# A change to a kernel

A Trainium2 kernel in raw Bass. Each change is traced through the code before it is run; then its result is given, and at the end why.

## The inputs

From the reference program:

~~~python
kernel_name = 'mk_cond_resid_d2_seqx_r2_c74ad0'
~~~

The reference program's inputs, by name, type and shape:

~~~text
x: float32 [16, 512, 512]
itok_B_0_8: int32 [16]
itok_B_0_7: int32 [16]
L0_cond_W1: float32 [10, 512, 128]
L0_cond_b1: float32 [10, 128]
L0_cond_W2: float32 [10, 128, 512]
L0_cond_b2: float32 [10, 512]
L0_cond_gamma: float32 [10, 512]
L0_cond_beta: float32 [10, 512]
L1_cond_W1: float32 [512, 2048]
L1_cond_b1: float32 [2048]
L1_cond_W2: float32 [2048, 384]
L1_cond_b2: float32 [384]
L1_cond_We: float32 [8, 2048, 128]
L1_cond_be: float32 [8, 128]
~~~

## The kernel

This version passes the check below. Parts that the changes do not touch are left out, as marked.

~~~python
import numpy as np
import concourse.bass as bass
from concourse import mybir
P = 128
class Pair:
    def __init__(self, index):
        self.index = index
    def batch(self, b):
        return self.index * 2 + b
    def count(self, per_pair, extra):
        return self.index * per_pair + extra
    def front(self, per_pair, extra):
        return (self.index - 1) * per_pair + extra
def build(nc, xT, x, lang, expert, a_w1, a_b1, a_w2, a_b2, a_gamma, a_beta,
# ... lines 15 to 18 left out
    BATCHES, TOK, D = x.shape
    HID = m_b1.shape[0] * m_b1.shape[1]
# ... lines 21 to 23 left out
    KC = D // P
    TT = TOK // P
    HC = HID // P
    GROUPS = HC // 2
    WIDE = PART + SHARED + PART
    A11, A12, S4, A22, S1, S2, S3 = range(7)
    B11, B21, B22, T4, T1, T2, T3 = range(7)
    C11, C12, C22, C21 = range(4)
    place = [384]
    def sb(name, shape, dt=f32, over=None):
        size = 4
        for n in shape[1:]:
            size *= n
        at = place[0] if over is None else homes[over]
        if over is None:
            place[0] += (size + 31) // 32 * 32
        homes[name] = at
        return nc.alloc_sbuf_tensor_at(name, shape, dt, offset=at)
    homes = {}
    HI, LO = 0, 1
    w1 = sb("w1", [P, 2, 2, 7, 2 * P], f32r)
# ... lines 45 to 47 left out
    bo = sb("bo", [P, 7, 2, 2, TOK], f32r)
    bo_raw = sb("bo_raw", [P, 7, 2, 2, TOK], f32, "bo")
    g = sb("g", [P, 2, 2, 2, 2, TOK], f32r)
    g_raw = sb("g_raw", [P, 2, 2, 2, 2, TOK], f32, "g")
# ... lines 52 to 64 left out
    m_bias = sb("m_bias", [P, 2, D])
    a21 = sb("a21", [P, 2, 2 * P])
    ident = sb("ident", [P, P])
    m_b1_sb = sb("m_b1_sb", [P, HC])
    mean_var = sb("mean_var", [P, 2, TT, 2])
    var_eps = sb("var_eps", [P, 2 * TT])
    rstd = sb("rstd", [P, 2 * TT])
    stats = sb("stats", [P, 6])
# ... lines 73 to 79 stand in the diff
    w2_kept = nc.dram_tensor("w2_kept", [GROUPS, P, 2, 2, SHARED], f32r, kind="Internal").ap()
    up_a, up_b, up_c = (nc.alloc_psum_tensor(f"up_{n}", [P, TOK], f32) for n in "abc")
    down = [nc.alloc_psum_tensor(f"down{t}", [P, D], f32) for t in range(TT)]
    aux = nc.alloc_psum_tensor("aux", [P, TOK], f32)
    def sem(name):
        return nc.alloc_semaphore(name)
    def sems(name, n):
        return [sem(f"{name}{j}") for j in range(n)]
    in_w1, in_w2, in_w1raw = sems("in_w1_", 2), sems("in_w2_", 2), sems("in_w1raw_", 2)
# ... lines 89 to 91 left out
    in_x = [sems(f"in_x{b}_", TT) for b in range(2)]
    in_aw = [sems(f"in_aw{b}_", 2) for b in range(2)]
    in_b1, in_vec, in_gamma, in_mb = (sems(n, 2) for n in ("in_b1_", "in_vec", "in_gamma", "in_mb"))
    in_const = sem("in_const")
    out_done = [sems(f"out_done{b}_", TT) for b in range(2)]
    pe_p = [None, *sems("pe_p", 8)[1:]]
    pe_h, pe_y = sems("pe_h", 2), sems("pe_y", 2)
    pe_a1, pe_a2 = sem("pe_a1"), sem("pe_a2")
    pe_tr = sems("pe_tr", 2)
    act_s1, act_gelu, act_ghi = sem("act_s1"), sem("act_gelu"), sem("act_ghi")
    act_xhi, act_h0, act_h0hi = sem("act_xhi"), sem("act_h0"), sem("act_h0hi")
    act_b12, act_bhi, act_thi = sem("act_b12"), sem("act_bhi"), sem("act_thi")
    act_w1hi, act_w2hi = sem("act_w1hi"), sem("act_w2hi")
    dve_q, dve_u2, dve_c12, dve_c22, dve_c21 = (sem(n) for n in ("dve_q", "dve_u2", "dve_c12", "dve_c22", "dve_c21"))
    dve_glo, dve_xlo, dve_h0lo, dve_blo, dve_t = (sem(n) for n in ("dve_glo", "dve_xlo", "dve_h0lo", "dve_blo", "dve_t"))
    dve_u, dve_st, dve_mv, dve_var, dve_gm, dve_x1 = (
        sem(n) for n in ("dve_u", "dve_st", "dve_mv", "dve_var", "dve_gm", "dve_x1"))
    dve_out = sems("dve_out", 2)
    dve_w1, dve_w2 = sem("dve_w1"), sem("dve_w2")
# ... lines 111 to 117 stand in the diff
    def raw(ap):
        return ap.bitcast(f32)
    def xT_tile(m, b, k):
        return (g[:, b, k % 2, k // 2], g_raw[:, b, k % 2, k // 2]) if m is first else (xTs[:, k % 2], xTs_raw[:, k % 2])
    def aw_tile(m, b, n):
        return (xTs[:, n], xTs_raw[:, n]) if m is first and b == 1 else (aw[:, n], aw_raw[:, n])
    def h0_tile(m, b):
# ... lines 125 to 132 stand in the diff
        return resid[:, 1, n, :] if m is first and b == 1 else vecs[:, n, :]
    B2, GAMMA, BETA = range(3)
    def before(i):
        return pairs[i.index - 1]
# ... lines 137 to 141 left out
    def slots_free(eng, i, b, k):
        if k >= 2:
            group_done(eng, i, b, k - 2)
        elif i is not first:
            group_done(eng, before(i), b, k - 2 + GROUPS)
    ADAPTER_UP = {0: (0, 0), 1: (0, 2), 2: (1, 0), 3: (1, 2)}
# ... lines 148 to 154 stand in the diff
        return eng.matmul(bank, a_lo, b_hi, start=False, stop=closes, skip_group_check=True)
    def product(eng, bank, k, of_w, of_x, opens, closes):
        for c in range(2):
            s = slice(c * P, (c + 1) * P)
            last = three_passes(eng, bank[:, :], w1[:, k % 2, HI, of_w, s], w1[:, k % 2, LO, of_w, s],
# ... lines 160 to 183 stand in the diff
            eng.wait_ge(dve_c12, i.count(GROUPS, k))
# ... lines 185 to 217 stand in the diff
            eng.wait_ge(dve_w2, k + 1)
        else:
            eng.wait_ge(dve_w2, GROUPS)
            eng.wait_ge(in_w2[k % 2], pr.count(8 * GROUPS, 16 * (k // 2 + 1)))
        eng.wait_ge(pool_e[b], pr.count(GROUPS, k + 1))
        cols = slice(b * PART, b * PART + D)
        for h in range(2):
            tile = (C11, C21)[h] if b == 0 else (C12, C22)[h]
            eng.wait_ge(dve_glo, pr.count(4 * GROUPS, 4 * k + tile + 1))
            for t in range(TT):
# ... lines 228 to 233 left out
                last = three_passes(eng, down[t][:, :], g[:, b, k % 2, h, HI, s], g[:, b, k % 2, h, LO, s],
# ... lines 235 to 240 left out
    def pe_adapter_up(eng, m, b, k, bank=aux):
# ... lines 242 to 261 left out
    def pe_first_up(eng, b, bank):
        eng.wait_ge(in_aw[b][0], 16)
        wt = aw_tile(first, b, 0)[1]
        for k in range(KC):
            eng.wait_ge(in_xT[b][k], 16)
            eng.matmul(bank[:, :], wt[:, LO, k * P:(k + 1) * P], xT_tile(first, b, k)[1][:, LO, :],
# ... lines 268 to 285 stand in the diff
        eng.matmul(bank[:, :], h0_tile(first, b)[1][:, LO, s], aw_tile(first, b, 1)[1][:, LO, :],
                   start=False, stop=True, skip_group_check=True).then_inc(pe_a2, 1)
    def pe_transpose(eng, m, b, c, bank=aux):
        for t in range(TT):
            last = eng.transpose(bank[:, t * P:(t + 1) * P], x1[:, b, t, c * P:(c + 1) * P], ident[:, :])
        last.then_inc(pe_tr[b], 1)
    def pe_step(eng, i, m, k):
# ... lines 293 to 301 stand in the diff
            pe_transpose(eng, i, 0, 3)
        if m and k == GROUPS - 1:
            eng.wait_ge(dve_x1, m.count(2 * TT, 2 * TT))
            eng.wait_ge(dve_c21, i.count(GROUPS, k))
            pe_transpose(eng, m, 1, 0, up_b)
            eng.wait_ge(act_h0, m.count(2, 2))
            pe_transpose(eng, m, 0, 0)
# ... lines 309 to 360 left out
    def act_g(eng, i, k, tile):
# ... lines 362 to 371 left out
        values = g_raw[:, b, k % 2, h, LO, :]
        source = (up_a[:, :], u2[:, :], q[:, :], values)[tile]
        j = k + h * GROUPS
        eng.activation(values, source, ACT.Gelu, bias=m_b1_sb[:, j:j + 1]).then_inc(act_gelu, 1)
        eng.wait_ge(act_gelu, i.count(4 * GROUPS, 4 * k + tile + 1))
        eng.copy(g[:, b, k % 2, h, HI, :], values).then_inc(act_ghi, 1)
    def act_xT_hi(eng, m, b, k):
        tile, values = xT_tile(m, b, k)
        eng.wait_ge(in_xT[b][k], m.count(16, 16))
        eng.copy(tile[:, HI, :], values[:, LO, :]).then_inc(act_xhi, 1)
    def act_relu(eng, m, b, bank=aux):
        tile, values = h0_tile(m, b)
        eng.wait_ge(pe_a1, m.count(2 * KC, (b + 1) * KC))
        eng.wait_ge(in_b1[b], m.count(16, 16))
        if m is not first:
            eng.wait_ge(pe_a2, m.count(2 * TT, b * TT))
            if b == 0:
                eng.wait_ge(dve_t, m.count(8, 0))
                eng.wait_ge(pool_tlo, m.count(8, 0))
        eng.activation(values[:, LO, :], bank[:, :], ACT.Relu, bias=a_b1_sb[:, b:b + 1]).then_inc(act_h0, 1)
        if m is first:
            return
        eng.wait_ge(act_h0, m.count(2, b + 1))
        eng.copy(tile[:, HI, :], values[:, LO, :]).then_inc(act_h0hi, 1)
    def act_aw_hi(eng, m, b, n):
# ... lines 397 to 402 stand in the diff
    def act_b11_hi(eng, m, c, bank=aux):
        eng.wait_ge(pe_tr[0], m.count(KC, c + 1))
        eng.wait_ge(pe_p[1], m.count(GROUPS, 0))
        eng.copy(bo[:, B11, c, HI, :], bank[:, :]).then_inc(act_bhi, 1)
    def act_b22_hi(eng, m, c, bank=aux):
        eng.wait_ge(pe_tr[1], m.count(KC, 2 + c + 1))
        eng.wait_ge(pe_p[3], m.count(GROUPS, 0))
        eng.copy(bo[:, B22, c, HI, :], bank[:, :]).then_inc(act_bhi, 1)
    def act_b21_hi(eng, m, c, bank=aux):
# ... lines 412 to 424 stand in the diff
        eng.wait_ge(pool_s, 4 * (k + 1))
        eng.copy(w1[:, k % 2, HI, :, :], w1_raw[:, k % 2, LO, :, :]).then_inc(act_w1hi, 1)
    def act_w2_hi(eng, k):
        eng.wait_ge(in_w2[k % 2], 16 * (k // 2 + 1))
        eng.copy(w2[:, k % 2, :, HI, PART:D], w2_raw[:, k % 2, :, LO, PART:D]).then_inc(act_w2hi, 1)
    def act_step(eng, i, m, k):
# ... lines 431 to 436 left out
        if k == 0 and i is not first:
            act_t_hi(eng, i, T3, 1)
            act_t_hi(eng, i, T2, 1)
        if i is not first and k < GROUPS - 1:
            load_w1(eng, i, k + 1)
        if m and k == GROUPS - 1:
            load_w1(eng, m, 0)
        act_first_sum(eng, i, k)
# ... lines 445 to 452 stand in the diff
            if k in (2, 4):
                act_relu(eng, m, k // 2 - 1)
            if k in ADAPTER_UP:
# ... lines 456 to 504 left out
    def dve_g_lo(eng, i, k, tile):
        b, h = ((0, 0), (1, 0), (1, 1), (0, 1))[tile]
        eng.wait_ge(act_ghi, i.count(4 * GROUPS, 4 * k + tile + 1))
        eng.tensor_tensor(g[:, b, k % 2, h, LO, :], g_raw[:, b, k % 2, h, LO, :],
                          raw(g[:, b, k % 2, h, HI, :]), ALU.subtract).then_inc(dve_glo, 1)
# ... lines 510 to 526 left out
    def dve_xT_lo(eng, m, b, k):
        tile, values = xT_tile(m, b, k)
        eng.wait_ge(act_xhi, m.front(2 * KC, b * KC + k + 1))
        eng.tensor_tensor(tile[:, LO, :], values[:, LO, :], raw(tile[:, HI, :]), ALU.subtract).then_inc(dve_xlo, 1)
    def dve_h0_lo(eng, m, b):
        tile, values = h0_tile(m, b)
# ... lines 533 to 539 left out
    def dve_moments(eng, m, b, t):
        n = b * TT + t + 1
        eng.wait_ge(dve_u, m.front(2 * TT, n))
# ... lines 543 to 546 left out
        eng.wait_ge(dve_mv, m.count(2 * TT, n))
        eng.tensor_scalar(var_eps[:, n - 1:n], mean_var[:, b, t, 1:2], EPS, None, ALU.add).then_inc(dve_var, 1)
        if t == 0:
# ... lines 550 to 555 stand in the diff
        eng.bn_stats(stats[:, :], bank[:, :]).then_inc(dve_st, 1)
        eng.wait_ge(dve_st, n)
        eng.memset(spare[:, :], 0.0)
        eng.bn_aggr(mean_var[:, b, t, :], stats[:, :]).then_inc(dve_mv, 1)
        eng.wait_ge(dve_mv, n)
        eng.tensor_scalar(var_eps[:, n - 1:n], mean_var[:, b, t, 1:2], EPS, None, ALU.add).then_inc(dve_var, 1)
        if t == 0:
            eng.wait_ge(in_gamma[b], 16)
        eng.scalar_tensor_tensor(out=bank[:, :], in0=bank[:, :], scalar=mean_var[:, b, t, 0:1],
                                 in1=vec_tile(first, b, GAMMA), op0=ALU.subtract, op1=ALU.mult).then_inc(dve_gm, 1)
# ... lines 566 to 570 left out
        eng.scalar_tensor_tensor(out=x1[:, b, t, :], in0=bank[:, :], scalar=rstd[:, n - 1:n],
                                 in1=x1[:, b, t, :], op0=ALU.mult, op1=ALU.add).then_inc(dve_x1, 1)
    def dve_finish(eng, m, b, t):
# ... lines 574 to 576 left out
        eng.scalar_tensor_tensor(out=x1[:, b, t, :], in0=x1[:, b, t, :], scalar=rstd[:, n - 1:n],
                                 in1=xs_tile(m, b, t), op0=ALU.mult, op1=ALU.add).then_inc(dve_x1, 1)
    def dve_b_lo(eng, m, of, c, bank=aux):
        eng.wait_ge(act_bhi, m.count(6, (B11, B22, B21).index(of) * 2 + c + 1))
        eng.tensor_tensor(bo[:, of, c, LO, :], bank[:, :], raw(bo[:, of, c, HI, :]),
                          ALU.subtract).then_inc(dve_blo, 1)
    def dve_t1(eng, m, c, bank=aux):
# ... lines 584 to 600 stand in the diff
        eng.tensor_tensor(w1[:, k % 2, LO, :, :], w1_raw[:, k % 2, LO, :, :], raw(w1[:, k % 2, HI, :, :]),
                          ALU.subtract).then_inc(dve_w1, 1)
    def dve_w2_lo(eng, k):
        eng.wait_ge(act_w2hi, k + 1)
        eng.tensor_tensor(w2[:, k % 2, :, LO, PART:D], w2_raw[:, k % 2, :, LO, PART:D],
                          raw(w2[:, k % 2, :, HI, PART:D]), ALU.subtract).then_inc(dve_w2, 1)
# ... lines 607 to 612 stand in the diff
            dve_b_lo(eng, i, B22, 1)
        if k > 0:
# ... lines 615 to 624 stand in the diff
            dve_b_lo(eng, i, B21, 1)
        if m:
# ... lines 627 to 659 left out
        if m and k in ADAPTER_DOWN:
            b, t = ADAPTER_DOWN[k]
            dve_add_adapter(eng, m, b, t, up_a)
            dve_add_adapter(eng, m, b, t + 1, up_c)
        if i is first and k < GROUPS - 1:
            dve_w1_lo(eng, k + 1)
        if m and k in ADAPTER_DOWN:
# ... lines 667 to 683 stand in the diff
        eng.tensor_tensor(tile[:, LO, :], values[:, LO, :], raw(tile[:, HI, :]), ALU.subtract).then_inc(aw_split, 1)
    def pool_biases(eng, m, b, t):
# ... lines 686 to 707 stand in the diff
        eng.wait_ge(dve_var, m.count(2 * TT, n))
        eng.tensor_tensor(rstd[:, n - 1:n], var_eps[:, n - 1:n], minus_half[:, :], ALU.pow).then_inc(pool_rstd, 1)
    def pool_residual(eng, i, b, t):
        eng.wait_ge(dve_x1, i.count(2 * TT, 2 * TT))
        eng.wait_ge(in_mb[b], i.count(16, 32))
        if i is not first:
            eng.wait_ge(out_done[b][t], i.count(16, 0))
        eng.tensor_tensor(resid[:, b, t, :], x1[:, b, t, :], m_bias[:, b, :], ALU.add).then_inc(pool_res, 1)
    def pool_expert(eng, i, b, k):
        cols = slice(0, PART) if b == 0 else slice(D, WIDE)
        hi, values = w2[:, k % 2, :, HI, cols], w2_raw[:, k % 2, :, LO, cols]
        eng.wait_ge(in_e[b][k % 2], i.count(8 * GROUPS, 16 * (k // 2 + 1)))
        eng.tensor_tensor(hi, values, ones[:, :, :].to_broadcast([P, 2, PART]), ALU.mult).then_inc(pool_eh[b], 1)
# ... lines 721 to 749 stand in the diff
        elif k > 0:
            pool_expert(eng, i, 1, k - 1)
        if k in (1, 2):
            for t in range(TT):
                pool_residual(eng, i, k - 1, t)
        if m:
            if k == 1:
                pool_aw_lo(eng, m, 0, 1)
                pool_expert(eng, i, 0, 1)
            if k == 2:
                pool_aw_lo(eng, m, 1, 0)
# ... lines 761 to 777 stand in the diff
        if k == GROUPS - 1:
            pool_expert(eng, i, 1, k)
    def load_xT(eng, m, b, k):
        if m is not first:
            eng.wait_ge(pe_a1, m.count(2 * KC, b * KC + k // 2 * 2))
        eng.dma_start(xT_tile(m, b, k)[1][:, LO, :], xT[m.batch(b), k, :, :]).then_inc(in_xT[b][k], 16)
    def load_aw(eng, m, b, n, language):
        if m is not first:
            if n == 0:
                eng.wait_ge(pe_a1, m.count(2 * KC, b * KC))
            else:
                eng.wait_ge(pe_a2, m.count(2 * TT, b * TT))
        src = a_w1 if n == 0 else a_w2
        eng.dma_start(aw_tile(m, b, n)[1][:, LO, :], src[language, :, :]).then_inc(in_aw[b][n], 16)
    def load_b1(eng, m, b, language):
        if m is not first:
            eng.wait_ge(act_h0, m.count(2, b - 1))
        eng.dma_start(a_b1_sb[:, b:b + 1], a_b1[language, :, :]).then_inc(in_b1[b], 16)
    def load_biases(eng, m, b, language):
        if m is pairs[1] and b == 0:
            eng.wait_ge(pool_first_beta, 2 * TT)
        elif m is not first:
# ... lines 800 to 805 stand in the diff
        eng.dma_start(vec_tile(m, b, GAMMA), a_gamma[language, :, :].to_broadcast([P, D])).then_inc(in_gamma[b], 16)
    def load_x(eng, m, b, ts=range(TT)):
        for t in ts:
            if m is not first:
                eng.wait_ge(dve_x1, m.count(2 * TT, (b - 1) * TT + t + 1))
            eng.dma_start(xs_tile(m, b, t), x[m.batch(b), t * P:(t + 1) * P, :]).then_inc(in_x[b][t], 16)
    def load_expert_bias(eng, m, b, expert_id):
        eng.wait_ge(pool_res, m.count(2 * TT, 0))
        eng.dma_start(m_bias[:, b, SHARED:D], m_be[expert_id, :, :].to_broadcast([P, PART])).then_inc(in_mb[b], 16)
    m_w2_groups = m_w2.rearrange("(h k p) n -> k p h n", h=2, p=P)
    m_we_groups = m_we.rearrange("e (h q) p r n -> e q r p h n", h=2)
    def load_w1_raw(eng, k):
        if k >= 2:
            eng.wait_ge(pe_p[4], k - 1)
            eng.wait_ge(kept_w1[k % 2], 16 * (k // 2))
        w = w1_raw[:, k % 2, LO]
        eng.dma_start(w[:, A11:A12 + 1, :], m_w1[k, :, :].rearrange("p (a n) -> p a n", a=2)).then_inc(in_w1raw[k % 2], 16)
        eng.dma_start(a21[:, k % 2, :], m_w1[k + GROUPS, :, 0:2 * P]).then_inc(in_w1raw[k % 2], 16)
        eng.dma_start(w[:, A22, :], m_w1[k + GROUPS, :, 2 * P:4 * P]).then_inc(in_w1raw[k % 2], 16)
# ... lines 825 to 857 left out
    def language_of(eng, m, b):
        return eng.value_load(lang[0:1, m.batch(b):m.batch(b) + 1], min_val=0, max_val=LANGS - 1)
# ... lines 860 to 930 left out
    def load_xT_pair(eng, m, b, k):
        if m:
            load_xT(eng, m, b, k)
            load_xT(eng, m, b, k + 1)
    def run(eng, step):
        for n, i in enumerate(pairs):
            for k in range(GROUPS):
                step(eng, i, pairs[n + 1] if n + 1 < PAIRS else None, k)
# ... lines 939 to 957 stand in the diff
            load_experts(eng, 0, experts)
            for b in range(2):
                eng.dma_start(m_bias[:, b, 0:SHARED], m_b2.to_broadcast([P, SHARED])).then_inc(in_mb[b], 16)
                load_expert_bias(eng, first, b, experts[b])
            load_w1_raw(eng, 1)
# ... lines 963 to 974 left out
        def _(eng):
# ... lines 976 to 981 left out
            pe_first_up(eng, 1, up_a)
            for t in range(TT):
                if t == 2:
                    eng.wait_ge(dve_x1, TT)
                    pe_transpose(eng, first, 0, 0, down[1])
# ... lines 987 to 995 stand in the diff
                    if t == TT - 1:
# ... lines 997 to 1056 stand in the diff
            dve_down_sum(eng, last_pair, 0, GROUPS - 1)
            dve_down_sum(eng, last_pair, 1, GROUPS - 1)
        @block.gpsimd
        def _(eng):
# ... lines 1061 to 1080 stand in the diff
def kernel(x, itok_B_0_8, itok_B_0_7, L0_cond_W1, L0_cond_b1, L0_cond_W2, L0_cond_b2,
           L0_cond_gamma, L0_cond_beta, L1_cond_W1, L1_cond_b1, L1_cond_W2, L1_cond_b2,
           L1_cond_We, L1_cond_be):
    import concourse.bacc as bacc
    from concourse.bass_utils import run_bass_kernel_spmd
    B, S, D = x.shape
    L, _, A = L0_cond_W1.shape
    HID = L1_cond_W1.shape[1]
    E, _, PART = L1_cond_We.shape
    KC, HC = D // P, HID // P
# ... lines 1091 to 1115 left out
~~~

## The check

Each version is built for the chip and then run in the instruction-level simulator with its race detector on. The run must end, and the outputs must be finite and agree with the reference within bounds. A version can fail by a data race, a semaphore race, a deadlock, NaN or inf, wrong values, a read of memory that it has not written, or a refusal by the build. The simulator fills memory that was never written with NaN and refuses most reads of bytes that still belong to an earlier tile.

## Change 1, to the kernel above

~~~diff
--- before.py
+++ after.py
@@ -73,7 +73,8 @@
     a_b1_sb = sb("a_b1_sb", [P, 2])
     spare = sb("spare", [P, 1])
     ones = sb("ones", [P, 1, 1])
-    ones_row = sb("ones_row", [P, P])
+    ones_row = sb("ones_row", [P, P], f32r)
+    ones_row_raw = sb("ones_row_raw", [P, P], f32, "ones_row")
     act_spare = sb("act_spare", [P, 1])
     minus_half = sb("minus_half", [P, 1])
     w1_kept = nc.dram_tensor("w1_kept", [GROUPS, P, 2, 7, 2 * P], f32r, kind="Internal").ap()
@@ -111,7 +112,8 @@
     pool_c, pool_ident, aw_rounded, aw_split = sem("pool_c"), sem("pool_ident"), sem("aw_rounded"), sem("aw_split")
     pool_xb, pool_rstd, pool_res, pool_tlo = sem("pool_xb"), sem("pool_rstd"), sem("pool_res"), sem("pool_tlo")
     act_ready = sem("act_ready")
-    pool_first_xb, pool_first_beta = sem("pool_first_xb"), sem("pool_first_beta")
+    in_b2, act_ones, act_b2hi, dve_b2lo = sems("in_b2_", 2), sem("act_ones"), sem("act_b2hi"), sem("dve_b2lo")
+    pool_first_beta = sem("pool_first_beta")
     pool_eh, pool_e, pool_s = sems("pool_eh", 2), sems("pool_e", 2), sem("pool_s")
     pairs = [Pair(n) for n in range(PAIRS)]
     first, last_pair = pairs[0], pairs[-1]
@@ -125,8 +127,8 @@
         return (bo[:, T4, 1], bo_raw[:, T4, 1]) if m is first and b == 1 else (h0[:, :], h0_raw[:, :])
     def t2_raw(c):
         return h0_raw[:, c, :]
-    def x_b2_tile(t):
-        return g_raw[:, 0, t % 2, t // 2, HI, :]
+    def b2_row(b):
+        return bo[0:1, T3, b, :, :], bo_raw[0:1, T3, b, :, :]
     def xs_tile(m, b, t):
         return resid[:, 0, t, :] if m is first and b == 1 else xs[:, t, :]
     def vec_tile(m, b, n):
@@ -148,7 +150,7 @@
     ADAPTER_DOWN = {2: (0, 0), 3: (0, 2), 4: (1, 0), 5: (1, 2)}
     ADAPTER_WEIGHTS = {0: (0, 0), 1: (0, 1), 2: (1, 0), 4: (1, 1)}
     FIRST_BANKS = down, (up_b, down[0], down[3], aux)
-    WARMING = 20
+    WARMING = 36
     def three_passes(eng, bank, a_hi, a_lo, b_hi, b_lo, opens, closes):
         eng.matmul(bank, a_hi, b_hi, start=opens, stop=False, skip_group_check=True)
         eng.matmul(bank, a_hi, b_lo, start=False, stop=False, skip_group_check=True)
@@ -160,24 +162,45 @@
                                 bo[:, of_x, c, HI, :], bo[:, of_x, c, LO, :],
                                 opens and c == 0, closes and c == 1)
         return last
+    B_ORDER = (B11, B22, B21)
+    def new_product(eng, i, bank, of_w, of_x, opens, closes):
+        for c in range(2):
+            s = slice(c * P, (c + 1) * P)
+            if of_x in B_ORDER:
+                eng.wait_ge(act_bhi, i.count(6, B_ORDER.index(of_x) * 2 + c + 1))
+            else:
+                eng.wait_ge(act_thi, i.count(8, t_order(i).index((of_x, c)) + 1))
+            x_hi = bo[:, of_x, c, HI, :]
+            eng.matmul(bank[:, :], w1[:, 0, HI, of_w, s], x_hi, start=opens and c == 0, stop=False, skip_group_check=True)
+            eng.matmul(bank[:, :], w1[:, 0, LO, of_w, s], x_hi, start=False, stop=False, skip_group_check=True)
+        for c in range(2):
+            s = slice(c * P, (c + 1) * P)
+            if of_x in B_ORDER:
+                eng.wait_ge(dve_blo, i.count(6, B_ORDER.index(of_x) * 2 + c + 1))
+            else:
+                eng.wait_ge(pool_tlo, i.count(8, t_order(i).index((of_x, c)) + 1))
+            last = eng.matmul(bank[:, :], w1[:, 0, HI, of_w, s], bo[:, of_x, c, LO, :], start=False,
+                              stop=closes and c == 1, skip_group_check=True)
+        return last
+    def up_product(eng, i, bank, k, of_w, of_x, opens, closes):
+        if k == 0:
+            return new_product(eng, i, bank, of_w, of_x, opens, closes)
+        return product(eng, bank, k, of_w, of_x, opens, closes)
     def pe_p1(eng, i, m, k):
         if i is first:
             eng.wait_ge(dve_w1, k + 1)
         else:
             eng.wait_ge(in_w1[k % 2], i.count(8 * GROUPS, 16 * (k // 2 + 1) - 8 * GROUPS))
-        if k == 0:
-            eng.wait_ge(dve_blo, i.count(6, 2))
-            if i is not first:
-                eng.wait_ge(act_b12, i.count(2, 2))
+        if k == 0 and i is not first:
+            eng.wait_ge(act_b12, i.count(2, 2))
         if i is not first or k > 0:
             eng.wait_ge(act_gelu, i.count(4 * GROUPS, 4 * (k - 1) + C11 + 1))
         if m and k - 1 in ADAPTER_DOWN:
             b, t = ADAPTER_DOWN[k - 1]
             eng.wait_ge(dve_u, m.front(2 * TT, b * TT + t + 1))
-        product(eng, up_a, k, A11, B11, True, False).then_inc(pe_p[1], 1)
+        up_product(eng, i, up_a, k, A11, B11, True, False).then_inc(pe_p[1], 1)
     def pe_p5(eng, i, m, k):
-        if k == 0:
-            eng.wait_ge(pool_tlo, i.count(8, 2))
+        if k == 0 and i is not first:
             eng.wait_ge(dve_blo, i.count(6, 3))
             eng.wait_ge(dve_t, i.count(8, 4))
         if i is not first or k > 0:
@@ -185,33 +208,28 @@
         if m and k - 1 in ADAPTER_DOWN:
             b, t = ADAPTER_DOWN[k - 1]
             eng.wait_ge(dve_u, m.front(2 * TT, b * TT + t + 2))
-        product(eng, up_c, k, S1, T1, True, False).then_inc(pe_p[5], 1)
+        up_product(eng, i, up_c, k, S1, T1, True, False).then_inc(pe_p[5], 1)
     def pe_p6(eng, i, m, k):
-        if k == 0:
-            eng.wait_ge(pool_tlo, i.count(8, TLO_ORDER.index((T2, 1)) + 1))
+        if k == 0 and i is not first:
             eng.wait_ge(dve_blo, i.count(6, 5))
             eng.wait_ge(dve_t, i.count(8, 7))
         if m and k == GROUPS - 1:
             eng.wait_ge(act_b12, m.count(2, 1))
         if i is not first or k > 0:
             eng.wait_ge(dve_c21, i.count(GROUPS, k))
-        product(eng, up_b, k, S2, T2, True, False).then_inc(pe_p[6], 1)
+        up_product(eng, i, up_b, k, S2, T2, True, False).then_inc(pe_p[6], 1)
     def pe_p2(eng, i, k):
-        if k == 0:
-            eng.wait_ge(dve_blo, i.count(6, 6))
         eng.wait_ge(act_s1, i.count(GROUPS, k + 1))
-        product(eng, up_a, k, A12, B21, False, True).then_inc(pe_p[2], 1)
+        up_product(eng, i, up_a, k, A12, B21, False, True).then_inc(pe_p[2], 1)
     def pe_p3(eng, i, k):
         eng.wait_ge(dve_q, i.count(GROUPS, k + 1))
-        product(eng, up_c, k, S4, B22, False, True).then_inc(pe_p[3], 1)
+        up_product(eng, i, up_c, k, S4, B22, False, True).then_inc(pe_p[3], 1)
     def pe_p7(eng, i, k):
         eng.wait_ge(dve_u2, i.count(GROUPS, k + 1))
-        product(eng, up_b, k, S3, T3, False, False).then_inc(pe_p[7], 1)
+        up_product(eng, i, up_b, k, S3, T3, False, False).then_inc(pe_p[7], 1)
     def pe_p4(eng, i, k):
-        if k == 0:
-            eng.wait_ge(pool_tlo, i.count(8, 8))
         eng.wait_ge(dve_c22, i.count(GROUPS, k + 1))
-        product(eng, up_b, k, A22, T4, False, True).then_inc(pe_p[4], 1)
+        up_product(eng, i, up_b, k, A22, T4, False, True).then_inc(pe_p[4], 1)
     def pe_down(eng, pr, b, k):
         opens, closes = k % 2 == 0, k % 2 == 1
         if pr is first:
@@ -268,18 +286,16 @@
                        start=k == 0, stop=k == KC - 1, skip_group_check=True).then_inc(pe_a1, 1)
     def pe_first_tile(eng, b, t, bank):
         s = slice(t * P, (t + 1) * P)
-        if b == 0:
-            eng.wait_ge(pool_first_xb, t + 1)
-            eng.matmul(bank[:, :], ident[:, :], x_b2_tile(t), start=True, stop=False, skip_group_check=True)
-        else:
-            eng.wait_ge(in_x[1][t], 16)
-            if t > 0:
-                eng.wait_ge(dve_x1, 1 if t == 1 else TT)
-            eng.matmul(bank[:, :], ident[:, :], xs_tile(first, 1, t), start=True, stop=False, skip_group_check=True)
-            if t == 0:
-                eng.wait_ge(in_vec[1], 32)
-            eng.matmul(bank[:, :], ones_row[0:1, :], vec_tile(first, 1, B2)[0:1, :], start=False, stop=False,
-                       skip_group_check=True)
+        eng.wait_ge(in_x[b][t], 16)
+        if b == 1 and t > 0:
+            eng.wait_ge(dve_x1, 1 if t == 1 else TT)
+        eng.matmul(bank[:, :], ident[:, :], xs_tile(first, b, t), start=True, stop=False, skip_group_check=True)
+        if t == 0:
+            eng.wait_ge(act_ones, 1)
+            eng.wait_ge(dve_b2lo, b + 1)
+        row = b2_row(b)[0]
+        eng.matmul(bank[:, :], ones_row[0:1, :], row[:, HI, :], start=False, stop=False, skip_group_check=True)
+        eng.matmul(bank[:, :], ones_row[0:1, :], row[:, LO, :], start=False, stop=False, skip_group_check=True)
         if t == 0:
             eng.wait_ge(act_h0, b + 1)
             eng.wait_ge(in_aw[b][1], 16)
@@ -293,9 +309,11 @@
         if i is not first or k > 0:
             pe_p1(eng, i, m, k)
         pe_p5(eng, i, m, k)
-        if k == 0:
-            if i is not first:
-                eng.wait_ge(dve_c21, i.count(GROUPS, 0))
+        if k == 0 and i is first:
+            pe_transpose(eng, i, 0, 2, down[1])
+            pe_transpose(eng, i, 0, 3, down[2])
+        elif k == 0:
+            eng.wait_ge(dve_c21, i.count(GROUPS, 0))
             pe_transpose(eng, i, 0, 2, up_b)
             eng.wait_ge(dve_blo, i.count(6, 4))
             eng.wait_ge(dve_t, i.count(8, 6))
@@ -397,6 +415,10 @@
         tile, values = aw_tile(m, b, n)
         eng.wait_ge(in_aw[b][n], m.count(16, 16))
         eng.copy(tile[:, HI, :], values[:, LO, :]).then_inc(aw_rounded, 1)
+    def act_b2_hi(eng, b):
+        row, values = b2_row(b)
+        eng.wait_ge(in_b2[b], 16)
+        eng.copy(row[:, HI, :], values[:, LO, :]).then_inc(act_b2hi, 1)
     def act_b12_copy(eng, m, c, bank=aux):
         eng.wait_ge(pe_tr[1], m.count(KC, c + 1))
         eng.copy(b12[:, c, :], bank[:, :]).then_inc(act_b12, 1)
@@ -412,13 +434,15 @@
         eng.wait_ge(pe_tr[0], m.count(KC, 2 + c + 1))
         eng.wait_ge(pe_p[2], m.count(GROUPS, 0))
         eng.copy(bo[:, B21, c, HI, :], bank[:, :]).then_inc(act_bhi, 1)
-    T_ORDER = [(T1, 0), (T1, 1), (T3, 0), (T2, 0), (T3, 1), (T2, 1), (T4, 0), (T4, 1)]
-    TLO_ORDER = [(T1, 0), (T1, 1), (T3, 0), (T2, 0), (T3, 1), (T2, 1), (T4, 0), (T4, 1)]
+    def t_order(i):
+        if i is first:
+            return [(T1, 0), (T1, 1), (T2, 0), (T2, 1), (T3, 0), (T3, 1), (T4, 0), (T4, 1)]
+        return [(T1, 0), (T1, 1), (T3, 0), (T2, 0), (T3, 1), (T2, 1), (T4, 0), (T4, 1)]
     T_PRODUCT = {T1: 5, T2: 6, T3: 7, T4: 4}
     def t_values(of, c):
         return {T1: t1[:, c, :], T2: t2_raw(c)}.get(of, bo_raw[:, of, c, LO, :])
     def act_t_hi(eng, m, of, c):
-        eng.wait_ge(dve_t, m.count(8, T_ORDER.index((of, c)) + 1))
+        eng.wait_ge(dve_t, m.count(8, t_order(m).index((of, c)) + 1))
         eng.wait_ge(pe_p[T_PRODUCT[of]], m.count(GROUPS, 0))
         eng.copy(bo[:, of, c, HI, :], t_values(of, c)).then_inc(act_thi, 1)
     def act_w1_hi(eng, k):
@@ -445,8 +469,8 @@
         if i is first and k % 2 == 1:
             act_w2_hi(eng, 1 if k == 1 else k - 1)
         if k == 0:
-            act_b21_hi(eng, i, 0, up_b)
-            act_b21_hi(eng, i, 1)
+            act_b21_hi(eng, i, 0, down[1] if i is first else up_b)
+            act_b21_hi(eng, i, 1, down[2] if i is first else aux)
             act_t_hi(eng, i, T4, 0)
             act_t_hi(eng, i, T4, 1)
         if m:
@@ -550,6 +574,10 @@
             eng.wait_ge(in_gamma[b], m.count(16, 16))
         eng.scalar_tensor_tensor(out=x1[:, b, t, :], in0=x1[:, b, t, :], scalar=mean_var[:, b, t, 0:1],
                                  in1=vec_tile(m, b, GAMMA), op0=ALU.subtract, op1=ALU.mult).then_inc(dve_gm, 1)
+    def dve_b2_lo(eng, b):
+        row, values = b2_row(b)
+        eng.wait_ge(act_b2hi, b + 1)
+        eng.tensor_tensor(row[:, LO, :], values[:, LO, :], raw(row[:, HI, :]), ALU.subtract).then_inc(dve_b2lo, 1)
     def dve_first_moments(eng, b, t, bank):
         n = b * TT + t + 1
         eng.wait_ge(pe_a2, n)
@@ -584,17 +612,22 @@
         eng.wait_ge(act_b12, m.count(2, c + 1))
         eng.wait_ge(pool_tlo, m.count(8, 0))
         eng.tensor_tensor(t1[:, c, :], b12[:, c, :], bank[:, :], ALU.subtract).then_inc(dve_t, 1)
-    def dve_t3_t2(eng, m, c, bank=aux):
+    def dve_t3(eng, m, c, bank=aux):
         eng.wait_ge(act_bhi, m.count(6, 2 + c + 1))
         eng.wait_ge(pe_p[7], m.count(GROUPS, 0))
         eng.tensor_tensor(bo_raw[:, T3, c, LO, :], bank[:, :], b12[:, c, :], ALU.subtract).then_inc(dve_t, 1)
+    def dve_t2(eng, m, c, bank=aux):
+        eng.wait_ge(pe_tr[1], m.count(KC, 2 + c + 1))
         eng.wait_ge(pe_a2, m.count(2 * TT, 2 * TT))
         eng.wait_ge(dve_t, m.count(8, c + 1))
         eng.tensor_tensor(t2_raw(c), bank[:, :], t1[:, c, :], ALU.subtract).then_inc(dve_t, 1)
+    def dve_t3_t2(eng, m, c, bank=aux):
+        dve_t3(eng, m, c, bank)
+        dve_t2(eng, m, c, bank)
     def dve_t4(eng, m, c, bank=aux):
         eng.wait_ge(act_bhi, m.count(6, 4 + c + 1))
         eng.wait_ge(pe_p[4], m.count(GROUPS, 0))
-        eng.wait_ge(dve_t, m.count(8, T_ORDER.index((T2, c)) + 1))
+        eng.wait_ge(dve_t, m.count(8, t_order(m).index((T2, c)) + 1))
         eng.tensor_tensor(bo_raw[:, T4, c, LO, :], bank[:, :], t2_raw(c), ALU.subtract).then_inc(dve_t, 1)
     def dve_w1_lo(eng, k):
         eng.wait_ge(act_w1hi, k + 1)
@@ -607,6 +640,10 @@
     def dve_step(eng, i, m, k):
         if k > 0:
             dve_sum_c21(eng, i, k - 1)
+            if i is first and k == 1:
+                dve_w2_lo(eng, 0)
+                dve_g_lo(eng, i, 0, C12)
+                dve_g_lo(eng, i, 0, C22)
         elif i is not first:
             dve_sum_c21(eng, before(i), GROUPS - 1)
             dve_t3_t2(eng, i, 1)
@@ -615,10 +652,16 @@
             dve_g_lo(eng, i, k - 1, C21)
         elif i is not first:
             dve_g_lo(eng, before(i), GROUPS - 1, C21)
+        if i is first and k == 0:
+            dve_b_lo(eng, i, B21, 0, down[1])
+            dve_b_lo(eng, i, B21, 1, down[2])
         dve_sum_q(eng, i, k)
+        if i is first and k == 0:
+            dve_t4(eng, i, 0, down[1])
+            dve_t4(eng, i, 1, down[2])
         if i is first and k % 2 == 1:
             dve_w2_lo(eng, 1 if k == 1 else k - 1)
-        if k == 0:
+        if k == 0 and i is not first:
             dve_t4(eng, i, 0, up_b)
             dve_b_lo(eng, i, B21, 0, up_b)
             dve_t4(eng, i, 1)
@@ -667,17 +710,16 @@
             b, t = ADAPTER_DOWN[k]
             dve_moments(eng, m, b, t)
             dve_moments(eng, m, b, t + 1)
-        if i is first and k == 0:
-            dve_w2_lo(eng, 0)
+        if i is first and k % 2 == 1 and k > 1:
+            dve_w2_lo(eng, k)
         if m and k == GROUPS - 1:
             dve_b_lo(eng, m, B11, 1)
             dve_t1(eng, m, 1)
             dve_t3_t2(eng, m, 0, up_c)
             dve_b_lo(eng, m, B22, 0, up_c)
-        dve_g_lo(eng, i, k, C12)
-        dve_g_lo(eng, i, k, C22)
-        if i is first and k % 2 == 1 and k > 1:
-            dve_w2_lo(eng, k)
+        if i is not first or k > 0:
+            dve_g_lo(eng, i, k, C12)
+            dve_g_lo(eng, i, k, C22)
     def pool_aw_lo(eng, m, b, n):
         tile, values = aw_tile(m, b, n)
         eng.wait_ge(aw_rounded, m.front(4, 2 * b + n + 1))
@@ -686,22 +728,16 @@
         n = 2 * (b * TT + t)
         eng.wait_ge(in_x[b][t], m.count(16, 16))
         if t == 0:
-            eng.wait_ge(in_vec[b], m.count(32, 32))
+            eng.wait_ge(in_vec[b], 16 + m.front(32, 32))
             eng.wait_ge(pool_res, m.count(2 * TT, (b - 1) * TT))
             eng.wait_ge(pe_tr[b], m.count(KC, 0))
         eng.tensor_tensor(x1[:, b, t, :], xs_tile(m, b, t), vec_tile(m, b, B2), ALU.add).then_inc(pool_xb, 1)
         eng.wait_ge(pool_xb, m.front(4 * TT, n + 1))
         eng.tensor_tensor(xs_tile(m, b, t), xs_tile(m, b, t), vec_tile(m, b, BETA), ALU.add).then_inc(pool_xb, 1)
-    def pool_first_x_b2(eng, t):
-        eng.wait_ge(in_x[0][t], 16)
+    def pool_first_x_beta(eng, b, t):
+        eng.wait_ge(in_x[b][t], 16)
         if t == 0:
-            eng.wait_ge(in_vec[0], 32)
-        eng.tensor_tensor(x_b2_tile(t), xs_tile(first, 0, t), vec_tile(first, 0, B2), ALU.add).then_inc(pool_first_xb, 1)
-    def pool_first_x_beta(eng, b, t):
-        if b == 1:
-            eng.wait_ge(in_x[1][t], 16)
-            if t == 0:
-                eng.wait_ge(in_vec[1], 32)
+            eng.wait_ge(in_vec[b], 16)
         eng.tensor_tensor(x1[:, b, t, :], xs_tile(first, b, t), vec_tile(first, b, BETA), ALU.add).then_inc(pool_first_beta, 1)
     def pool_rsqrt(eng, m, b, t):
         n = b * TT + t + 1
@@ -721,29 +757,77 @@
         eng.wait_ge(pool_eh[b], i.count(GROUPS, k + 1))
         eng.tensor_tensor(w2[:, k % 2, :, LO, cols], values, raw(hi), ALU.subtract).then_inc(pool_e[b], 1)
     def pool_t_lo(eng, m, of, c):
-        eng.wait_ge(act_thi, m.count(8, T_ORDER.index((of, c)) + 1))
+        eng.wait_ge(act_thi, m.count(8, t_order(m).index((of, c)) + 1))
         eng.tensor_tensor(bo[:, of, c, LO, :], t_values(of, c), raw(bo[:, of, c, HI, :]),
                           ALU.subtract).then_inc(pool_tlo, 1)
-    def pool_weight_sums(eng, k):
+    def pool_weight_sums(eng, k, part=None):
         w = w1_raw[:, k % 2, LO]
-        eng.wait_ge(in_w1raw[k % 2], 48 * (k // 2 + 1))
-        eng.tensor_tensor(w[:, S1, :], a21[:, k % 2, :], w[:, A22, :], ALU.add).then_inc(pool_s, 1)
-        eng.tensor_tensor(w[:, S3, :], w[:, A11, :], a21[:, k % 2, :], ALU.subtract).then_inc(pool_s, 1)
-        eng.wait_ge(pool_s, 4 * k + 1)
-        eng.tensor_tensor(w[:, S2, :], w[:, S1, :], w[:, A11, :], ALU.subtract).then_inc(pool_s, 1)
-        eng.wait_ge(pool_s, 4 * k + 3)
-        eng.tensor_tensor(w[:, S4, :], w[:, A12, :], w[:, S2, :], ALU.subtract).then_inc(pool_s, 1)
+        if part != 1:
+            eng.wait_ge(in_w1raw[k % 2], 48 * (k // 2 + 1))
+            eng.tensor_tensor(w[:, S1, :], a21[:, k % 2, :], w[:, A22, :], ALU.add).then_inc(pool_s, 1)
+            eng.tensor_tensor(w[:, S3, :], w[:, A11, :], a21[:, k % 2, :], ALU.subtract).then_inc(pool_s, 1)
+        if part != 0:
+            eng.wait_ge(pool_s, 4 * k + 1)
+            eng.tensor_tensor(w[:, S2, :], w[:, S1, :], w[:, A11, :], ALU.subtract).then_inc(pool_s, 1)
+            eng.wait_ge(pool_s, 4 * k + 3)
+            eng.tensor_tensor(w[:, S4, :], w[:, A12, :], w[:, S2, :], ALU.subtract).then_inc(pool_s, 1)
+    def pool_roots(eng, m, k):
+        if k - 1 in ADAPTER_DOWN:
+            b, t = ADAPTER_DOWN[k - 1]
+            pool_rsqrt(eng, m, b, t)
+            pool_rsqrt(eng, m, b, t + 1)
+    def pool_first_step(eng, i, m, k):
+        if k == 0:
+            pool_aw_lo(eng, m, 0, 0)
+            pool_t_lo(eng, i, T4, 0)
+            pool_t_lo(eng, i, T4, 1)
+            for t in range(TT):
+                pool_residual(eng, i, 0, t)
+        pool_roots(eng, m, k)
+        if k == 4:
+            pool_biases(eng, m, 1, 0)
+            pool_biases(eng, m, 1, 1)
+        if k % 2 == 1:
+            pool_expert(eng, i, 0, k - 1)
+            pool_expert(eng, i, 1, k - 1)
+        elif k > 0:
+            pool_expert(eng, i, 1, k - 1)
+        if k == 1:
+            pool_aw_lo(eng, m, 0, 1)
+            pool_expert(eng, i, 0, 1)
+        if k == 5:
+            pool_biases(eng, m, 1, 2)
+            pool_biases(eng, m, 1, 3)
+        if 1 <= k < GROUPS - 1:
+            pool_weight_sums(eng, k + 1)
+        if k == 2:
+            pool_aw_lo(eng, m, 1, 0)
+        if k == 4:
+            pool_aw_lo(eng, m, 1, 1)
+        if k in (1, 2):
+            pool_biases(eng, m, 0, 2 * k - 2)
+            pool_biases(eng, m, 0, 2 * k - 1)
+        if k == 2:
+            for t in range(TT):
+                pool_residual(eng, i, 1, t)
+        if k == GROUPS - 1:
+            for of, c in t_order(m)[:4]:
+                pool_t_lo(eng, m, of, c)
+        if k % 2 == 1 and k > 1:
+            pool_expert(eng, i, 0, k)
+        if k == GROUPS - 1:
+            pool_expert(eng, i, 1, k)
     def pool_step(eng, i, m, k):
+        if i is first:
+            pool_first_step(eng, i, m, k)
+            return
         if k == 0:
-            if i is not first:
-                pool_t_lo(eng, i, T3, 1)
-                pool_t_lo(eng, i, T2, 1)
+            pool_t_lo(eng, i, T3, 1)
+            pool_t_lo(eng, i, T2, 1)
             if m:
                 pool_aw_lo(eng, m, 0, 0)
             pool_t_lo(eng, i, T4, 0)
             pool_t_lo(eng, i, T4, 1)
-        if i is first and 1 <= k < GROUPS - 1:
-            pool_weight_sums(eng, k + 1)
         if k % 2 == 1:
             pool_expert(eng, i, 0, k - 1)
             pool_expert(eng, i, 1, k - 1)
@@ -761,17 +845,14 @@
             if k in (1, 2):
                 pool_biases(eng, m, 0, 2 * (k - 1))
                 pool_biases(eng, m, 0, 2 * (k - 1) + 1)
-            if k - 1 in ADAPTER_DOWN:
-                b, t = ADAPTER_DOWN[k - 1]
-                pool_rsqrt(eng, m, b, t)
-                pool_rsqrt(eng, m, b, t + 1)
+            pool_roots(eng, m, k)
             if k == 4:
                 pool_aw_lo(eng, m, 1, 1)
             if k in (4, 5):
                 pool_biases(eng, m, 1, 2 * (k - 4))
                 pool_biases(eng, m, 1, 2 * (k - 4) + 1)
             if k == GROUPS - 1:
-                for of, c in ((T1, 0), (T1, 1), (T3, 0), (T2, 0)):
+                for of, c in t_order(m)[:4]:
                     pool_t_lo(eng, m, of, c)
         if k % 2 == 1 and not (m and k == 1):
             pool_expert(eng, i, 0, k)
@@ -800,6 +881,10 @@
             eng.wait_ge(pool_xb, m.front(4 * TT, 2 * b * TT))
         for n, src in ((B2, a_b2), (BETA, a_beta)):
             eng.dma_start(vec_tile(m, b, n), src[language, :, :].to_broadcast([P, D])).then_inc(in_vec[b], 16)
+    def load_first_b2(eng, b, language):
+        eng.dma_start(b2_row(b)[1][:, LO, :], a_b2[language, :, :]).then_inc(in_b2[b], 16)
+    def load_first_beta(eng, b, language):
+        eng.dma_start(vec_tile(first, b, BETA), a_beta[language, :, :].to_broadcast([P, D])).then_inc(in_vec[b], 16)
     def load_gamma(eng, m, b, language):
         if m is not first:
             eng.wait_ge(dve_gm, m.count(2 * TT, b * TT))
@@ -939,19 +1024,16 @@
     with nc.Block() as block:
         @block.sync
         def _(eng):
-            language = language_of(eng, first, 0)
-            load_aw(eng, first, 0, 0, language)
-            load_b1(eng, first, 0, language)
-            load_aw(eng, first, 0, 1, language)
-            load_biases(eng, first, 0, language)
-            load_gamma(eng, first, 0, language)
-            language = language_of(eng, first, 1)
-            load_aw(eng, first, 1, 0, language)
-            load_b1(eng, first, 1, language)
-            load_aw(eng, first, 1, 1, language)
-            load_biases(eng, first, 1, language)
-            load_gamma(eng, first, 1, language)
-            load_w1_raw(eng, 0)
+            for b in range(2):
+                language = language_of(eng, first, b)
+                load_aw(eng, first, b, 0, language)
+                load_first_b2(eng, b, language)
+                load_b1(eng, first, b, language)
+                load_aw(eng, first, b, 1, language)
+                load_first_beta(eng, b, language)
+                load_gamma(eng, first, b, language)
+                if b == 0:
+                    load_w1_raw(eng, 0)
             eng.dma_start(m_b1_sb[:, :], m_b1).then_inc(in_const, 16)
             load_w2_raw(eng, 0)
             experts = expert_ids(eng, first)
@@ -987,9 +1069,6 @@
                     pe_transpose(eng, first, 0, 1, down[2])
                 pe_first_tile(eng, 1, t, FIRST_BANKS[1][t])
             for t in range(TT):
-                if t == TT - 1:
-                    eng.wait_ge(act_h0, 2)
-                    pe_p1(eng, first, pairs[1], 0)
                 eng.wait_ge(dve_x1, TT + t + 1)
                 for c, bank in ((0, up_c), (1, up_b)):
                     last = eng.transpose(bank[:, t * P:(t + 1) * P], x1[:, 1, t, c * P:(c + 1) * P], ident[:, :])
@@ -997,60 +1076,70 @@
                         last.then_inc(pe_tr[1], 1)
             pe_transpose(eng, first, 1, 2, down[0])
             pe_transpose(eng, first, 1, 3, down[3])
+            eng.wait_ge(act_h0, 2)
+            pe_p1(eng, first, pairs[1], 0)
             run(eng, pe_step)
             pe_down(eng, last_pair, 0, GROUPS - 1)
             pe_down(eng, last_pair, 1, GROUPS - 2)
             pe_down(eng, last_pair, 1, GROUPS - 1)
         @block.scalar
         def _(eng):
-            for b in range(2):
-                for k in range(KC):
-                    load_xT(eng, first, b, k)
-                load_x(eng, first, b)
+            for k in range(KC):
+                load_xT(eng, first, 0, k)
             eng.wait_ge(pool_c, 4)
-            eng.activation(act_spare[:, :], minus_half[:, :], ACT.Relu).then_inc(act_ready, 1)
+            eng.activation(act_spare[:, :], minus_half[:, :], ACT.Gelu).then_inc(act_ready, 1)
+            eng.copy(ones_row[:, :], ones_row_raw[:, :]).then_inc(act_ones, 1)
+            load_x(eng, first, 0)
+            act_b2_hi(eng, 0)
+            for k in range(KC):
+                load_xT(eng, first, 1, k)
+            load_x(eng, first, 1)
             act_relu(eng, first, 0)
+            act_b2_hi(eng, 1)
+            act_w1_hi(eng, 0)
             act_relu(eng, first, 1, up_a)
             act_b11_hi(eng, first, 0, down[1])
             act_b11_hi(eng, first, 1, down[2])
-            act_w1_hi(eng, 0)
+            act_w2_hi(eng, 0)
             act_b12_copy(eng, first, 0, up_c)
             act_b12_copy(eng, first, 1, up_b)
             act_t_hi(eng, first, T1, 0)
             act_t_hi(eng, first, T1, 1)
             act_b22_hi(eng, first, 0, down[0])
+            act_t_hi(eng, first, T2, 0)
+            act_t_hi(eng, first, T2, 1)
             act_b22_hi(eng, first, 1, down[3])
             act_t_hi(eng, first, T3, 0)
-            act_t_hi(eng, first, T2, 0)
             act_t_hi(eng, first, T3, 1)
-            act_t_hi(eng, first, T2, 1)
-            act_w2_hi(eng, 0)
             eng.wait_ge(in_const, 16)
             run(eng, act_step)
             act_g(eng, last_pair, GROUPS - 1, C21)
         @block.vector
         def _(eng):
+            dve_b2_lo(eng, 0)
             for t in range(TT):
                 dve_first_moments(eng, 0, t, FIRST_BANKS[0][t])
                 if t > 0:
                     dve_first_finish(eng, 0, t - 1, FIRST_BANKS[0][t - 1])
+                if t == 1:
+                    dve_b2_lo(eng, 1)
             dve_first_finish(eng, 0, 3, FIRST_BANKS[0][3])
+            dve_w1_lo(eng, 0)
             for t in range(TT):
                 dve_first_moments(eng, 1, t, FIRST_BANKS[1][t])
                 if t > 0:
                     dve_first_finish(eng, 1, t - 1, FIRST_BANKS[1][t - 1])
-                if t == 1:
-                    dve_b_lo(eng, first, B11, 0, down[1])
-                    dve_b_lo(eng, first, B11, 1, down[2])
-                if t == 2:
-                    dve_w1_lo(eng, 0)
             dve_first_finish(eng, 1, 3, FIRST_BANKS[1][3])
+            dve_b_lo(eng, first, B11, 0, down[1])
+            dve_b_lo(eng, first, B11, 1, down[2])
             dve_t1(eng, first, 0, down[1])
             dve_t1(eng, first, 1, down[2])
-            dve_t3_t2(eng, first, 0, down[0])
+            dve_t2(eng, first, 0, down[0])
+            dve_t2(eng, first, 1, down[3])
             dve_b_lo(eng, first, B22, 0, down[0])
-            dve_t3_t2(eng, first, 1, down[3])
             dve_b_lo(eng, first, B22, 1, down[3])
+            dve_t3(eng, first, 0, down[0])
+            dve_t3(eng, first, 1, down[3])
             run(eng, dve_step)
             dve_sum_c21(eng, last_pair, GROUPS - 1)
             dve_g_lo(eng, last_pair, GROUPS - 1, C21)
@@ -1061,20 +1150,26 @@
             eng.memset(minus_half[:, :], -0.5).then_inc(pool_c, 1)
             eng.memset(ident[:, :], 0.0).then_inc(pool_c, 1)
             eng.memset(ones[:, :, :], 1.0).then_inc(pool_c, 1)
-            eng.memset(ones_row[:, :], 1.0).then_inc(pool_c, 1)
+            eng.memset(ones_row_raw[:, :], 1.0).then_inc(pool_c, 1)
             eng.wait_ge(pool_c, 4)
             eng.affine_select(out=ident[:, :], in_=ident[:, :], compare_op=ALU.not_equal, fill=1.0,
                               base=0, pattern=[[-1, P]], channel_multiplier=1).then_inc(pool_ident, 1)
+            pool_first_x_beta(eng, 0, 0)
+            pool_first_x_beta(eng, 0, 1)
+            pool_first_x_beta(eng, 0, 2)
+            pool_rsqrt(eng, first, 0, 0)
+            pool_first_x_beta(eng, 0, 3)
+            pool_rsqrt(eng, first, 0, 1)
+            pool_weight_sums(eng, 0, 0)
+            pool_rsqrt(eng, first, 0, 2)
+            pool_weight_sums(eng, 0, 1)
+            pool_rsqrt(eng, first, 0, 3)
+            pool_first_x_beta(eng, 1, 0)
             for t in range(TT):
-                pool_first_x_b2(eng, t)
-            for t in range(TT):
-                pool_first_x_beta(eng, 0, t)
-                pool_rsqrt(eng, first, 0, t)
-            pool_weight_sums(eng, 0)
-            for t in range(TT):
-                pool_first_x_beta(eng, 1, t)
+                if t < TT - 1:
+                    pool_first_x_beta(eng, 1, t + 1)
                 pool_rsqrt(eng, first, 1, t)
-            for of, c in TLO_ORDER[:6]:
+            for of, c in t_order(first)[:6]:
                 pool_t_lo(eng, first, of, c)
             pool_weight_sums(eng, 1)
             run(eng, pool_step)
~~~

### Trace

1. The hunks in order.
   - `ones_row` becomes f32r with an f32 alias. `in_b2_`, `act_ones`, `act_b2hi` and `dve_b2lo` are added; `pool_first_xb` goes.
   - `b2_row(b)` puts the first pair's b2 in partition 0 of `bo[T3, b]`. WARMING becomes 36.
   - `new_product` replaces `product` at k = 0 with waits per chunk. pe_p1, pe_p2, pe_p4, pe_p5 and pe_p6 drop or narrow their waits.
   - `pe_first_tile` adds x and a split b2 row. The first pair's B21 transposes move to `down[1]` and `down[2]`.
   - `t_order(i)` replaces T_ORDER. `dve_t3_t2` is split. `dve_w2_lo` and `dve_g_lo` move.
   - `in_vec` counts change. `pool_first_step` is new. The prologues on all five queues are reordered.

2. Who writes the ones? Pool's memset of `ones_row_raw` is the fourth `pool_c` increment. ACT waits `pool_c` 4, copies it in place to f32r and raises `act_ones`. PE waits `act_ones` 1 at t = 0. The bytes are written before the read.

3. Who writes the b2 rows? `load_first_b2` fills LO and raises `in_b2[b]` by 16. ACT waits 16 and writes HI. DVE waits `act_b2hi` b+1, rewrites LO and raises `dve_b2lo`. PE waits b+1. Each row is [1, 512], for D = 512 and TOK = 512 (KC = TT = 4).
   Can `dve_t3` overwrite a row early? It waits `act_bhi` 3 or 4, which needs `pe_tr[1]` 3 or 4. Those transposes follow every first tile on PE, and the Trainium skill states that matmuls complete in program order. Closed.

4. In the printed lines `ident` was formerly covered by `pool_first_xb`. Ahead of its `ident` matmul, `pe_first_tile` now waits only for `in_x`, and for `dve_x1` when b = 1 and t > 0. `pool_ident` still exists, and the lines at the top of the PE block that could wait on it are left out, so nothing printed shows a fault.

5. `in_vec` gets 16 from the first pair. For pair 1, `16 + m.front(32, 32)` is 48 = 16 + 32. For pair 2 it is 80. `load_biases` for pair 1, b = 0 waits `pool_first_beta` 8, so the later DMA cannot satisfy the early wait of 16. For b = 1 it waits `pool_xb` 8, on work that Pool does after all eight betas. Counts agree.

6. The prologue is tested for a cycle.
   - DVE `dve_b2_lo(1)` at t = 1 needs ACT `act_b2_hi(1)`, which follows only `act_relu(0)`, the `pool_c` wait and DMA waits.
   - `act_w1_hi(0)` needs `pool_s` 4. Pool's part 1 follows `pool_rsqrt(0,2)`, needing `dve_var` 3. DVE reaches that before `dve_w1_lo(0)`.
   - `act_relu(1)` follows `act_w1_hi(0)`, and PE's b = 1 tiles wait for it; none of the above waits on those tiles.
   - The split sums count 1, 2, then 3 and 4, matching `4*k+1` and `4*k+3`.
   No cycle.

7. Orders of T. DVE issues T1 0,1; T2 0,1; T3 0,1; T4 0,1 for the first pair, as `t_order(first)` says. ACT issues T1, B22 0, T2, B22 1, T3, T4, and Pool uses the same T order. `dve_blo` runs B11, B22, B21. For later pairs T3 0, T2 0, T3 1, T2 1 is kept. Every index matches.

8. PSUM reuse without the removed waits.
   - p1 into `up_a`: `act_h0` 2 precedes it.
   - p5 into `up_c`: `act_thi` 1 implies `dve_t` 1, which implies `act_b12` 1, the reader of `up_c`.
   - p6 into `up_b`: `act_thi` 3 implies `act_b12` 2.
   - Transposes into `down[1]` and `down[2]` follow p5, which waited `pool_tlo` 2, hence `dve_t` 2; the B11 readers precede t1 on DVE and p1 waited `dve_blo` 2.
   - Later `pe_down` into `down` waits `dve_glo` 4, raised in DVE step 1, after both `dve_t4`.
   All writes are ordered after the readers.

9. Do ACT and DVE read one bank together? `act_b22_hi(0, down[0])` waits `pe_tr[1]` 3 and follows ACT's T1 copies. `dve_t2(0, down[0])` now waits `pe_tr[1]` 3, `pe_a2` 8 and `dve_t` 1. Formerly `dve_t3`'s wait on `act_bhi` came first. No semaphore orders these two reads; both become ready near `dve_t` 2. ACT has the T1,1 copy to do first, while DVE goes straight to t2, which staggers them but guarantees nothing. The Trainium skill says that ACT and VectorE reads of one bank and quadrant collide on the chip. Both are reads, so no bytes race; whether the check counts it is not printed. For `down[3]`, ACT's B22 1 follows T2 1, which needs `dve_t` 4, so that pair is ordered.

10. `new_product` arithmetic: per chunk hi·hi, lo·hi and hi·lo, the same three terms. `start` occurs only at c = 0, and `stop` on the last matmul. Slot 0 is right for k = 0. B21 waits are `act_bhi` 5, 6 and `dve_blo` 5, 6. Values are kept.

11. `pool_first_step`, with GROUPS taken as 8. k = 0: residual b = 0 needs `dve_x1` 8 and `in_mb` 32, both produced without this step. It overwrites `resid[0]`, the x of b = 1, whose PE and Pool reads feed those x1 values. k = 3: `pool_roots` needs DVE's step 2 moments; DVE needs `dve_w1_lo(3)` first, whose sums Pool made at k = 2. k = 5: roots (1,0) and (1,1) need biases done at k = 4 and aw (1,1) done at k = 4. k = 7: four T values, then experts (0,7) and (1,7). Residual b = 1 at k = 2 precedes biases b = 1 at k = 4, whose wait is `pool_res` 8. No cycle.

12. DVE: C12 and C22 of k = 0 move into step 1 before C21, so `dve_glo` still counts C11, C12, C22, C21. `pe_down` already waited for C21 from step 1. `dve_w2_lo(0)` comes there too. `dve_w2_lo(k)` for k = 3, 5, 7 moves earlier; ACT's matching line is left out, and no cycle is shown.

13. The printed counts, orders and buffers close. The riskiest new access is the read of `down[0]` by `dve_t2(0)` beside ACT's B22 read: no line orders them, but neither writes, and ACT's preceding T1,1 copy separates them in the likely timing. All writers of `down[0]` are ordered by `pe_tr[1]` before the reads and by `dve_glo` after them. The forecast is a pass, with a bank conflict as the main alternative.

Verdict before the run: it passes the check (chance of passing: 64 in 100).

### Result

The version failed with a data race.

~~~text
PsumBankConflict: PSUM bank conflict (core 0): Activation READ(down0) and the earlier DVE READ(down0) both use PSUM bank 3, partitions 0-31, and nothing orders them: the earlier instruction is DVE instruction #56 and engine Activation is only synchronized with DVE instructions through #55.
Prior Instruction I-13159 : DVE TensorTensor wait:S[dve_t]>=1 out=[dt.float32@h0_raw_62_set:[[1024, 128], [1, 512]]] in=[dt.float32@down0_set:[[512, 128], [1, 512]], dt.float32@t1_64_set:[[1024, 128], [1, 512]]] op=AluOpType.subtract  update:S[dve_t]++1
Current Instruction I-10764 : ACT TensorCopy wait:S[pe_p3]>=0 out=[dt.float32r@bo_53_set+4096:[[14336, 128], [1, 512]]] in=[dt.float32@down0_set:[[512, 128], [1, 512]]]  update:S[act_bhi]++1
~~~

## Trying a fix

Step 9 found it: DVE #56 is `dve_t2(eng, first, 0, down[0])`, and ACT, synchronized only through #55, reads `down0` for B22. Splitting `dve_t3_t2` lost the order. ACT must first observe `dve_t` 3, the wait already in its T2,0 copy; `down[3]` already has `dve_t` 4.

~~~diff
--- before.py
+++ after.py
@@ -1106,6 +1106,6 @@
             act_t_hi(eng, first, T1, 0)
             act_t_hi(eng, first, T1, 1)
+            act_t_hi(eng, first, T2, 0)
             act_b22_hi(eng, first, 0, down[0])
-            act_t_hi(eng, first, T2, 0)
             act_t_hi(eng, first, T2, 1)
             act_b22_hi(eng, first, 1, down[3])
~~~

ACT now waits for `dve_t` 3 before it reads `down[0]`, so the third T subtraction has finished its read. `dve_t2` waits for nothing that B22 raises, so no cycle appears, and the sequences of `act_thi` and `act_bhi` increments stay as they were. The later DVE reads of `down[0]` wait for `act_bhi` 3. The remaining risk is a later fault in the rewritten steps or beside left-out lines. Chance of passing: 83 in 100.

The patched version deadlocked.

~~~text
DeadlockException: Deadlock detected!
simulate(): machine quiescent with 19 timeline(s) still parked — deadlock:
  core 0 I-11042: parked on SemWait { wait: SyncWait { sync_type: semaphore, id: 187, ant_name: Some("dve_t"), wait_mode: sem_ge_imm, wait_value: Some(10), wait_reg: None }, receive_overhead_ns: 4 }
  core 0 I-13617: parked on SemWait { wait: SyncWait { sync_type: semaphore, id: 177, ant_name: Some("act_w2hi"), wait_mode: sem_ge_imm, wait_value: Some(8), wait_reg: None }, receive_overhead_ns: 7 }
  core 0 I-13619: parked on DeviceAcquire { device: Engine { engine: DVE, component: WAIT_STAGE }, role: OTHER, parts: DeviceParts { mask: 65535, mode: 0 } }
  core 0 I-13621: parked on DeviceAcquire { device: Engine { engine: DVE, component: WAIT_STAGE }, role: OTHER, parts: DeviceParts { mask: 65535, mode: 0 } }
[cut]
~~~

### A second try, on top of the first

The first fault is gone; a deadlock that it hid shows now. `act_w2hi` 8 is the wait of `dve_w2_lo(eng, 7)`. `dve_t` 10 is 8 + 2, which `act_t_hi` requests for pair 1's T1,1. The change moved `dve_w2_lo(eng, k)` in front of `dve_t1(eng, m, 1)`, which alone raises `dve_t` to 10. DVE is therefore parked ahead of that subtraction, while ACT, parked on `dve_t`, likely has `act_w2_hi(eng, 7)` behind it in left-out lines. Only k = GROUPS - 1 has both. A repair can let DVE issue pair 1's T work before the rounding wait in that step. The former place, after C22, suits ACT's unchanged order; groups 3 and 5 can stay early, where no such work follows. The message is cut after four entries.

~~~diff
--- before.py
+++ after.py
@@ -711,5 +711,5 @@
             dve_moments(eng, m, b, t)
             dve_moments(eng, m, b, t + 1)
-        if i is first and k % 2 == 1 and k > 1:
+        if i is first and k % 2 == 1 and 1 < k < GROUPS - 1:
             dve_w2_lo(eng, k)
         if m and k == GROUPS - 1:
@@ -721,4 +721,6 @@
             dve_g_lo(eng, i, k, C12)
             dve_g_lo(eng, i, k, C22)
+        if i is first and k == GROUPS - 1:
+            dve_w2_lo(eng, k)
     def pool_aw_lo(eng, m, b, n):
         tile, values = aw_tile(m, b, n)
~~~

In step 7 DVE now raises `dve_t` to 10 and beyond before it waits for `act_w2hi` 8, as the passing kernel did, so ACT can reach its rounding copy. Group 7 is still the eighth `dve_w2` increment, and groups 3 and 5 keep their places. The main risk is a further fault in the second pair, which the deadlock stopped, since `new_product` and the narrowed waits meet left-out lines there. Chance of passing: 78 in 100.

The patched version passed the check.

The pass confirms both orders in the simulator; the patched version was not run on a chip. It cures both faults. ACT's first B22 copy gives up its place ahead of T2,0, and `dve_w2_lo(eng, 7)` gives up its earlier place; groups 3 and 5 keep theirs. The place of `act_w2_hi(eng, 7)` was a guess at left-out lines, marked "likely". The pass agrees with it but does not print it.

## Why change 1 failed

Before the change, `eng.wait_ge(act_bhi, m.count(6, 2 + c + 1))` stood ahead of both subtracts in `dve_t3_t2`; the split left it in `dve_t3` alone. The Trainium skill's PSUM page decides the case: ScalarE and VectorE accesses to one bank and quadrant collide, read against read included. A colliding read mostly returns wrong data and the run ends with an error, so a run on a chip would go wrong whenever the two reads collide (not run).

The second fault has its own rule. A wait in an in-order queue holds back everything behind it, so a wait must not stand ahead of the work that its own producer needs. Before the change, `dve_w2_lo(eng, k)` stood behind that step's T work for the next pair and behind C22, which kept that rule.

The trace in hindsight. Step 9 found the exact pair and said "No semaphore orders these two reads", then let it go with "Both are reads, so no bytes race". Yet the same step cited the rule that two such reads collide. That settled the hazard on the chip; that the check counts it as a data race is shown by the result.

Step 13 then leaned on the stagger, "separates them in the likely timing", which is no order. Once `dve_t` is 2, ACT's T1,1 copy and DVE's t2 may start together, and nothing keeps ACT's next read, of `down[0]`, behind t2.

Step 12 noticed that `dve_w2_lo` moves earlier and that ACT's matching line is left out, and concluded "no cycle is shown". The printed DVE hunk did show what the move put behind that wait at k = 7: the next pair's `dve_t1` and `dve_t3_t2`, on which ACT waits. With ACT's line unseen, the move was an open risk; the run showed the deadlock, and the patched version keeps the former order there.

Step 13's claim that the printed orders close contradicts step 9. Step 8 also names the wrong count for the first later writes of `down`: the first matmuls of `pe_down` (b = 0, h = 0) wait for `dve_glo` 1, for C11, and not for 4. A printed wait that orders them is `eng.wait_ge(dve_w2, k + 1)`, since `dve_w2_lo(eng, 0)` now runs in DVE step 1 after both `dve_t4`; the order that step 8 claims still holds. Step 9's account of `down[3]` holds: ACT's copy follows T2 c = 1, which needs `dve_t` 4.

To carry over. When a helper with one leading wait is split in two, check that each half still has an order against every other engine on its PSUM bank and quadrant. Count a ScalarE read and a VectorE read of one bank and quadrant as a conflict unless semaphores order them. When a wait moves earlier in a queue, check that its producer needs nothing that now stands behind it.
